# Edge loop of the convolution stage put on a shorter lookahead across all engines, and the node stage's semaphores given one meaning each

A Trainium2 kernel in raw Bass, reviewed for correctness before it was run.

## The reference

~~~python
import numpy as np
import jax
import jax.numpy as jnp
def _softmax(x, axis=-1):
    return jax.nn.softmax(x, axis=axis)
def _gelu(x):
    return jax.nn.gelu(x, approximate=True)
def _silu(x):
    return jax.nn.silu(x)
def _sigmoid(x):
    return jax.nn.sigmoid(x)
def _layernorm(x, axis=-1, eps=1e-05):
    m = jnp.mean(x, axis=axis, keepdims=True)
    v = jnp.var(x, axis=axis, keepdims=True)
    return (x - m) / jnp.sqrt(v + eps)
def _scatter_add(tgt, idx, src, axis=0):
    return tgt.at[idx].add(src)
def _segment_sum(src, seg, n):
    return jax.ops.segment_sum(src, seg, n)
kernel_name = 'mk_gnn_ffn_d1_gnn_r8_bdd047'
def setup_inputs(seed: int=0):
    np.random.seed(seed)
    _w = jnp.asarray
    def _rec_inputs():
        import jax
        import jax.numpy as jnp
        _gk = jax.random.key(seed)
        x = -6.415e-05 + 1 * jax.random.normal(jax.random.fold_in(_gk, 1), (6250, 512), jnp.float32)
        _s = jax.random.randint(jax.random.fold_in(_gk, 2), (50000,), 0, 6250, jnp.int32)
        _d = jax.random.randint(jax.random.fold_in(_gk, 3), (50000,), 0, 6250, jnp.int32)
        _loop = jnp.arange(6250, dtype=jnp.int32)
        src = jnp.concatenate([_s, _d, _loop])
        dst = jnp.concatenate([_d, _s, _loop])
        _o = jnp.argsort(dst, stable=True)
        src = src[_o]
        dst = dst[_o]
        return (x, src, dst)
    x, src, dst = _rec_inputs()
    def _L0_gnn_setup():
        import jax, jax.numpy as jnp
        import numpy as np
        N = 2500
        E = 40000
        LN_EPS = 1e-05
        NEG_SLOPE = 0.2
        def _segment_softmax(logits, seg, num_segments):
            m = jax.ops.segment_max(logits, seg, num_segments=num_segments)
            e = jnp.exp(logits - m[seg])
            s = jax.ops.segment_sum(e, seg, num_segments=num_segments)
            return e / s[seg]
        def _gat_conv(x, src, dst, W, a_s, a_d, b, concat):
            H, C = a_s.shape
            n = x.shape[0]
            h = (x @ W).reshape(n, H, C)
            alpha_s = jnp.einsum('nhc,hc->nh', h, a_s)
            alpha_d = jnp.einsum('nhc,hc->nh', h, a_d)
            logits = jax.nn.leaky_relu(alpha_s[src] + alpha_d[dst], NEG_SLOPE)
            alpha = _segment_softmax(logits, dst, n)
            msg = h[src] * alpha[:, :, None]
            out = jax.ops.segment_sum(msg, dst, num_segments=n)
            out = out.reshape(n, H * C) if concat else out.mean(axis=1)
            return out + b
        def _layer_norm(x, g, beta):
            mu = jnp.mean(x, axis=-1, keepdims=True)
            var = jnp.var(x, axis=-1, keepdims=True)
            return (x - mu) * jax.lax.rsqrt(var + LN_EPS) * g + beta
        def _forward(x, edge_index, W1, a_src1, a_dst1, b1, g1, beta1, W2, a_src2, a_dst2, b2, g2, beta2):
            n = x.shape[0]
            loops = jnp.arange(n, dtype=edge_index.dtype)
            src = jnp.concatenate([edge_index[0], loops])
            dst = jnp.concatenate([edge_index[1], loops])
            x_new = _gat_conv(x, src, dst, W1, a_src1, a_dst1, b1, concat=True)
            x_new = jax.nn.elu(_layer_norm(x_new, g1, beta1))
            x = x + x_new
            x_new = _gat_conv(x, src, dst, W2, a_src2, a_dst2, b2, concat=False)
            x_new = jax.nn.elu(_layer_norm(x_new, g2, beta2))
            return x + x_new
        key = jax.random.key(seed)
        ks = jax.random.split(key, 12)
        d = {}
        d['x'] = jax.random.normal(ks[0], (N, 512), dtype=jnp.float32)
        d['edge_index'] = jax.random.randint(ks[1], (2, E), 0, N, dtype=jnp.int64)
        s = 1.0 / np.sqrt(512.0)
        d['W1'] = jax.random.normal(ks[2], (512, 512), dtype=jnp.float32) * s
        d['a_src1'] = jax.random.normal(ks[3], (8, 64), dtype=jnp.float32) * s
        d['a_dst1'] = jax.random.normal(ks[4], (8, 64), dtype=jnp.float32) * s
        d['b1'] = jnp.zeros((512,), jnp.float32)
        d['g1'] = jnp.ones((512,), jnp.float32)
        d['beta1'] = jnp.zeros((512,), jnp.float32)
        d['W2'] = jax.random.normal(ks[5], (512, 512), dtype=jnp.float32) * s
        d['a_src2'] = jax.random.normal(ks[6], (1, 512), dtype=jnp.float32) * s
        d['a_dst2'] = jax.random.normal(ks[7], (1, 512), dtype=jnp.float32) * s
        d['b2'] = jnp.zeros((512,), jnp.float32)
        d['g2'] = jnp.ones((512,), jnp.float32)
        d['beta2'] = jnp.zeros((512,), jnp.float32)
        return d
    _L0_gnn_all = _L0_gnn_setup()
    _L0_gnn_in = {k: v for k, v in _L0_gnn_all.items() if k in ('W1', 'a_src1', 'a_dst1', 'b1', 'g1', 'beta1', 'W2', 'a_src2', 'a_dst2', 'b2', 'g2', 'beta2')}
    del _L0_gnn_all
    def _L0_ffn_setup():
        import jax, jax.numpy as jnp
        import numpy as np
        B, S, H, E, K, DF, SH = (8, 512, 512, 8, 2, 128, 512)
        key = jax.random.key(seed)
        ks = jax.random.split(key, 10)
        n = lambda i, shape, sc: jax.random.normal(ks[i], shape, jnp.float32) * sc
        return {'hidden_states': n(0, (B, S, H), 1.0), 'gate_w': n(1, (E, H), 0.05), 'w1': n(2, (E, H, DF), 0.05), 'b1': n(3, (E, DF), 0.01), 'w2': n(4, (E, DF, H), 0.05), 'b2': n(5, (E, H), 0.01), 'sw1': n(6, (H, SH), 0.05), 'sb1': n(7, (SH,), 0.01), 'sw2': n(8, (SH, H), 0.05), 'sb2': n(9, (H,), 0.01)}
    _L0_ffn_all = _L0_ffn_setup()
    _L0_ffn_in = {k: v for k, v in _L0_ffn_all.items() if k in ('gate_w', 'w1', 'b1', 'w2', 'b2', 'sw1', 'sb1', 'sw2', 'sb2')}
    del _L0_ffn_all
    return {'x': x, 'src': src, 'dst': dst, 'L0_gnn_W1': _L0_gnn_in['W1'], 'L0_gnn_a_src1': _L0_gnn_in['a_src1'], 'L0_gnn_a_dst1': _L0_gnn_in['a_dst1'], 'L0_gnn_b1': _L0_gnn_in['b1'], 'L0_gnn_g1': _L0_gnn_in['g1'], 'L0_gnn_beta1': _L0_gnn_in['beta1'], 'L0_gnn_W2': _L0_gnn_in['W2'], 'L0_gnn_a_src2': _L0_gnn_in['a_src2'], 'L0_gnn_a_dst2': _L0_gnn_in['a_dst2'], 'L0_gnn_b2': _L0_gnn_in['b2'], 'L0_gnn_g2': _L0_gnn_in['g2'], 'L0_gnn_beta2': _L0_gnn_in['beta2'], 'L0_ffn_gate_w': _L0_ffn_in['gate_w'], 'L0_ffn_w1': _L0_ffn_in['w1'], 'L0_ffn_b1': _L0_ffn_in['b1'], 'L0_ffn_w2': _L0_ffn_in['w2'], 'L0_ffn_b2': _L0_ffn_in['b2'], 'L0_ffn_sw1': _L0_ffn_in['sw1'], 'L0_ffn_sb1': _L0_ffn_in['sb1'], 'L0_ffn_sw2': _L0_ffn_in['sw2'], 'L0_ffn_sb2': _L0_ffn_in['sb2']}
def reference(x, src, dst, L0_gnn_W1, L0_gnn_a_src1, L0_gnn_a_dst1, L0_gnn_b1, L0_gnn_g1, L0_gnn_beta1, L0_gnn_W2, L0_gnn_a_src2, L0_gnn_a_dst2, L0_gnn_b2, L0_gnn_g2, L0_gnn_beta2, L0_ffn_gate_w, L0_ffn_w1, L0_ffn_b1, L0_ffn_w2, L0_ffn_b2, L0_ffn_sw1, L0_ffn_sb1, L0_ffn_sw2, L0_ffn_sb2):
    import jax
    import jax.numpy as jnp
    def _L0_gnn_ref(x, edge_index, W1, a_src1, a_dst1, b1, g1, beta1, W2, a_src2, a_dst2, b2, g2, beta2):
        import jax, jax.numpy as jnp
        import numpy as np
        N = 2500
        E = 40000
        LN_EPS = 1e-05
        NEG_SLOPE = 0.2
        def _segment_softmax(logits, seg, num_segments):
            m = jax.ops.segment_max(logits, seg, num_segments=num_segments)
            e = jnp.exp(logits - m[seg])
            s = jax.ops.segment_sum(e, seg, num_segments=num_segments)
            return e / s[seg]
        def _gat_conv(x, src, dst, W, a_s, a_d, b, concat):
            H, C = a_s.shape
            n = x.shape[0]
            h = (x @ W).reshape(n, H, C)
            alpha_s = jnp.einsum('nhc,hc->nh', h, a_s)
            alpha_d = jnp.einsum('nhc,hc->nh', h, a_d)
            logits = jax.nn.leaky_relu(alpha_s[src] + alpha_d[dst], NEG_SLOPE)
            alpha = _segment_softmax(logits, dst, n)
            msg = h[src] * alpha[:, :, None]
            out = jax.ops.segment_sum(msg, dst, num_segments=n)
            out = out.reshape(n, H * C) if concat else out.mean(axis=1)
            return out + b
        def _layer_norm(x, g, beta):
            mu = jnp.mean(x, axis=-1, keepdims=True)
            var = jnp.var(x, axis=-1, keepdims=True)
            return (x - mu) * jax.lax.rsqrt(var + LN_EPS) * g + beta
        def _forward(x, edge_index, W1, a_src1, a_dst1, b1, g1, beta1, W2, a_src2, a_dst2, b2, g2, beta2):
            n = x.shape[0]
            loops = jnp.arange(n, dtype=edge_index.dtype)
            src = jnp.concatenate([edge_index[0], loops])
            dst = jnp.concatenate([edge_index[1], loops])
            x_new = _gat_conv(x, src, dst, W1, a_src1, a_dst1, b1, concat=True)
            x_new = jax.nn.elu(_layer_norm(x_new, g1, beta1))
            x = x + x_new
            x_new = _gat_conv(x, src, dst, W2, a_src2, a_dst2, b2, concat=False)
            x_new = jax.nn.elu(_layer_norm(x_new, g2, beta2))
            return x + x_new
        return _forward(x, edge_index, W1, a_src1, a_dst1, b1, g1, beta1, W2, a_src2, a_dst2, b2, g2, beta2)
    def _L0_ffn_ref(hidden_states, gate_w, w1, b1, w2, b2, sw1, sb1, sw2, sb2):
        import jax, jax.numpy as jnp
        import numpy as np
        B, S, H, E, K, DF, SH = (8, 512, 512, 8, 2, 128, 512)
        x = hidden_states
        xf = x.reshape(-1, x.shape[-1])
        T = xf.shape[0]
        scores = jax.nn.softmax(xf @ gate_w.T, axis=-1)
        topk_w, topk_i = jax.lax.top_k(scores, K)
        topk_w = topk_w / (topk_w.sum(-1, keepdims=True) + 1e-20)
        combine = jnp.zeros((T, E), xf.dtype).at[jnp.arange(T)[:, None], topk_i].add(topk_w)
        h1 = jax.nn.relu(jnp.einsum('th,ehf->tef', xf, w1) + b1)
        eo = jnp.einsum('tef,efh->teh', h1, w2) + b2
        y = jnp.einsum('te,teh->th', combine, eo)
        shared = jax.nn.relu(xf @ sw1 + sb1) @ sw2 + sb2
        return (y + shared).reshape(x.shape)
    edge_index = jnp.stack([src, dst])
    x = x + _L0_gnn_ref(_layernorm(x, axis=-1), edge_index, L0_gnn_W1, L0_gnn_a_src1, L0_gnn_a_dst1, L0_gnn_b1, L0_gnn_g1, L0_gnn_beta1, L0_gnn_W2, L0_gnn_a_src2, L0_gnn_a_dst2, L0_gnn_b2, L0_gnn_g2, L0_gnn_beta2)
    x = x + _L0_ffn_ref(_layernorm(x, axis=-1)[None], L0_ffn_gate_w, L0_ffn_w1, L0_ffn_b1, L0_ffn_w2, L0_ffn_b2, L0_ffn_sw1, L0_ffn_sb1, L0_ffn_sw2, L0_ffn_sb2)[0]
    return x
_drawn_inputs = setup_inputs
def setup_inputs(seed=0):
    import zlib
    import numpy as np
    out = dict(_drawn_inputs(seed))
    spreads = {'L0_gnn_b1': (0.0, 0.1),
     'L0_gnn_g1': (1.0, 0.2),
     'L0_gnn_beta1': (0.0, 0.1),
     'L0_gnn_b2': (0.0, 0.1),
     'L0_gnn_g2': (1.0, 0.2),
     'L0_gnn_beta2': (0.0, 0.1)}
    factors = {'L0_ffn_b1': 50.441, 'L0_ffn_b2': 8.0, 'L0_ffn_sb1': 8.0, 'L0_ffn_sb2': 8.0}
    for name, (base, spread) in spreads.items():
        noise = np.random.default_rng([zlib.crc32(name.encode()), seed]).standard_normal(out[name].shape)
        drawn = base * np.exp(spread * noise) if base else spread * noise
        out[name] = jnp.asarray(drawn.astype(out[name].dtype))
    for name, factor in factors.items():
        out[name] = (out[name] * factor).astype(out[name].dtype)
    return out
~~~

## The kernel before

This version passed the check below.

Parts that the change does not touch are left out, as marked.

~~~python
from contextlib import ExitStack
import concourse.bass as bass
from concourse import mybir
ALU = mybir.AluOpType
ACT = mybir.ActivationFunctionType
AX = mybir.AxisListType
F32 = mybir.dt.float32
I32 = mybir.dt.int32
BF16 = mybir.dt.bfloat16
P = 128
D = 512
KT = D // P
EPS = 1e-5
SLOPE = 0.2
MAGIC_MINUS = float(0x5F3759DF - (1 << 31) - (1 << 22))
OUTSIDE = 30000.0
SPAN = 60.0
class Steps:
    def __init__(self, eng, sem, base=0):
        self.eng, self.sem, self.base, self.n = eng, sem, base, 0
    def link(self, ins):
        self.n += 1
# ... lines 23 to 27 left out
def gnn_ffn(nc, x, src, dst, W1, a_src1, a_dst1, b1, g1, beta1, W2, a_src2, a_dst2, b2, g2, beta2,
            gate_w, w1, fb1, w2, fb2, sw1, sb1, sw2, sb2, out):
    N = x.shape[0]
    E = src.shape[0]
    H = a_src1.shape[0]
    C = D // H
    NE = gate_w.shape[0]
    NT = -(-N // P)
    LAST = N - (NT - 1) * P
    CG = -(-(E + P) // (P * P))
    CH = P * CG
    NCH = -(-E // P)
    RING = 16
    QMAX = -(-(NCH + NT + 3 * NT) // RING) * 4
    VG = -(-4 * (QMAX + 2) // P)
    QG = -(-(QMAX + 2) // P)
    RW = D + 8
    FG = 3
    assert NT < 256 and int(OUTSIDE) // P >= NT
    assert NCH < CH and LAST > 0 and C * H == D and NE == 8
    with ExitStack() as ctx:
        def sb(name, shape, dt=F32):
            return ctx.enter_context(nc.sbuf_tensor(name, shape, dt))
        def sem(name):
            return ctx.enter_context(nc.semaphore(name))
        banks = [ctx.enter_context(nc.psum_tensor(f"bank{i}", [P, 512], F32)) for i in range(8)]
        acc_ps, nodes_ps, tr_ps, dense_ps, hid0_ps, hid1_ps, crep_ps, small_ps = banks
        edge_tab = nc.dram_tensor("edge_tab", (CH, 2 * P), F32).ap()
        rel_tab = nc.dram_tensor("rel_tab", (VG * P, P), BF16).ap()
        h_tab = [nc.dram_tensor(f"h_tab{i}", (N, RW), F32).ap() for i in (1, 2)]
        x1_tab = nc.dram_tensor("x1_tab", (N, D), F32).ap()
        acc_tab = nc.dram_tensor("acc_tab", (NT * P, RW), F32).ap()
# ... lines 60 to 70 left out
        WA = [sb("WA1", [P, KT, 16]), sb("WA2", [P, KT, 16])]
# ... lines 72 to 80 left out
        AS = sb("AS", [P, NT, 8])
        AD = sb("AD", [P, NT, 8])
        NRb = sb("NRb", [P, NT, 3, 16], BF16)
        ES = sb("ES", [P, NT, 8])
# ... lines 85 to 91 left out
        def setup_stage():
            dstage = ctx_stage.enter_context(nc.sbuf_tensor("dstage", [P, CG * P], I32))
            sstage = ctx_stage.enter_context(nc.sbuf_tensor("sstage", [P, CG * P], I32))
            et = ctx_stage.enter_context(nc.sbuf_tensor("et", [P, CG, 2 * P], F32))
            vt = ctx_stage.enter_context(nc.sbuf_tensor("vt", [P, VG, 2 * P], F32))
            cnt = ctx_stage.enter_context(nc.sbuf_tensor("cnt", [P, 64], F32))
            f = [ctx_stage.enter_context(nc.sbuf_tensor(f"f{i}", [P, 64], F32)) for i in range(8)]
            n_i = [ctx_stage.enter_context(nc.sbuf_tensor(f"n{i}", [P, 64], I32)) for i in range(4)]
            big = ctx_stage.enter_context(nc.sbuf_tensor("big", [P, VG, NT], F32))
            big2 = ctx_stage.enter_context(nc.sbuf_tensor("big2", [P, VG, NT], F32))
            big3 = ctx_stage.enter_context(nc.sbuf_tensor("big3", [P, QG, NT], F32))
            qt = ctx_stage.enter_context(nc.sbuf_tensor("qt", [P, QG], F32))
            qdiag = ctx_stage.enter_context(nc.sbuf_tensor("qdiag", [P, QG * P], F32))
            relb = ctx_stage.enter_context(nc.sbuf_tensor("relb", [P, VG, P], BF16))
            vnum = ctx_stage.enter_context(nc.sbuf_tensor("vnum", [P, VG], F32))
            vt_t = ctx_stage.enter_context(nc.sbuf_tensor("vt_t", [P, VG], F32))
            vt_c = ctx_stage.enter_context(nc.sbuf_tensor("vt_c", [P, VG], F32))
            vt_o = ctx_stage.enter_context(nc.sbuf_tensor("vt_o", [P, VG], F32))
            vt_ci = ctx_stage.enter_context(nc.sbuf_tensor("vt_ci", [P, VG], I32))
            junk = ctx_stage.enter_context(nc.sbuf_tensor("junk", [P, CG * P], BF16))
            dtile = ctx_stage.enter_context(nc.sbuf_tensor("dtile", [P, CG * P], I32))
            dtile_b = ctx_stage.enter_context(nc.sbuf_tensor("dtile_b", [P, CG * P], BF16))
            ab = ctx_stage.enter_context(nc.sbuf_tensor("ab", [P, 4, D], F32))
            gnat = ctx_stage.enter_context(nc.sbuf_tensor("gnat", [NE, D], F32))
            hbn = ctx_stage.enter_context(nc.sbuf_tensor("hbn", [12, P], F32))
            prod = ctx_stage.enter_context(nc.sbuf_tensor("prod", [P, D], F32))
# ... lines 118 to 127 left out
            NVEC = 6
# ... lines 129 to 131 left out
            with nc.Block() as block:
# ... lines 133 to 157 left out
                def _(pool):
                    nc.gpsimd.memset(ones[:], 1.0).then_inc(s_const, 1)
                    nc.gpsimd.memset(zero_b[:], 0.0).then_inc(s_const, 1)
                    nc.gpsimd.iota(iota_n[:], pattern=[[-1, P]], base=0, channel_multiplier=0, allow_small_or_imprecise_dtypes=True).then_inc(s_const, 1)
                    nc.gpsimd.iota(iota_p[:], pattern=[[0, 1]], base=0, channel_multiplier=1, allow_small_or_imprecise_dtypes=True).then_inc(s_const, 1)
                    nc.gpsimd.iota(vnum[:], pattern=[[P, VG]], base=0, channel_multiplier=1, allow_small_or_imprecise_dtypes=True).then_inc(s_const, 1)
                    pool.wait_ge(s_const, 5)
                    nc.gpsimd.affine_select(out=ident[:], in_=ones[:], compare_op=ALU.is_equal, fill=0.0, base=0, pattern=[[1, P]], channel_multiplier=-1).then_inc(s_const, 1)
                    nc.gpsimd.affine_select(out=sel[:], in_=ones[0:NE + 1, :].rearrange("p (a k) -> p a k", a=1).to_broadcast([NE + 1, NE, P]), compare_op=ALU.is_equal, fill=0.0, base=0, pattern=[[1, NE], [0, P]], channel_multiplier=-1).then_inc(s_const, 1)
                    nc.gpsimd.affine_select(out=less[:], in_=ones[:, 0:NE * NE].rearrange("p (a k) -> p a k", a=NE), compare_op=ALU.is_gt, fill=0.0, base=0, pattern=[[1, NE], [-1, NE]], channel_multiplier=0).then_inc(s_const, 1)
                    pool.wait_ge(s_etout, 16)
                    pool.wait_ge(s_vidx, 1)
# ... lines 170 to 265 left out
                def _(pe):
                    m = nc.tensor
                    pe.wait_ge(s_cnt, NT + 1)
                    pe.wait_ge(s_const, 8)
                    m.matmul(small_ps[:, 0:NT + 1], ones[:], cnt[:, 0:NT + 1], start=True, stop=True).then_inc(s_cntps, 1)
                    pe.wait_ge(s_tile, QG)
                    m.matmul(hid0_ps[:, 0:QG * P], ones[:], qdiag[:], start=True, stop=True).then_inc(s_tr, 1)
                    pe.wait_ge(s_rel, VG)
                    for k in range(VG):
# ... lines 275 to 303 left out
        BN = 2 + 8 + 1
        def project_stage():
# ... lines 306 to 313 left out
            KV = BN + 2
            HALF = (NT - 1) // 2
            with nc.Block() as block:
# ... lines 317 to 329 left out
                def _(pool):
                    def store(i, k, n=P):
                        pool.wait_ge(s_ho, 2 * i + k + 1)
                        pool.dma_start(tile_rows(h_tab[0], 2 * i + k, n), ho[k][0:n, :]).then_inc(s_st[k], 16)
                    with pool.Fori(0, HALF) as i:
                        store(i, 0)
# ... lines 336 to 387 left out
                def _(act):
                    a = nc.scalar
                    def copy_t(t, k):
                        act.wait_ge(s_tp, t + 1)
                        need(act, s_mm, t - 1)
                        a.copy(xTs[k][:], tr_ps[:].rearrange("p (k n) -> p k n", k=KT)).then_inc(s_tc, 1)
                    def copy_h(i, k):
                        t = 2 * i + k
# ... lines 396 to 400 left out
                        a.copy(AS[:, bass.ds(t, 1), :], small[:, 0:8].rearrange("p (a h) -> p a h", a=1))
                        a.copy(AD[:, bass.ds(t, 1), :], small[:, 8:16].rearrange("p (a h) -> p a h", a=1)).then_inc(s_ho, 1)
                    def both(i):
                        copy_t(2 * i + 1, 1)
# ... lines 405 to 412 left out
        def reference_stage(c, nh):
# ... lines 414 to 428 left out
            H_ = slice(0, nh)
# ... lines 430 to 454 left out
            with nc.Block() as block:
# ... lines 456 to 461 left out
                def _(pool):
                    def quad(i):
                        pool.wait_ge(s_free, i + 1)
                        nc.gpsimd.tensor_copy(idx[:], srcT[:, bass.ds(4 * i, 4)]).then_inc(s_idx, 1)
                        pool.wait_ge(s_idx, i + 1)
                        pool.sem_inc(s_tk, 1)
                        for k in range(4):
                            nc.gpsimd.indirect_dma_start(rows[:, k, :], None, h_tab[c],
                                                         bass.IndirectOffsetOnAxis(ap=idx[:, k:k + 1], axis=0)).then_inc(s_rows, 16)
                        pool.wait_ge(s_rows, 64 * i + 64)
                        pool.sem_inc(s_tk, 1)
                    each_quad(pool, quad)
                @block.sync
                def _(sp):
                    def quad(i):
                        sp.wait_ge(s_free, i + 1)
                        sp.dma_start(relB[:], rel_tab[bass.ds(4 * i, 4), :].rearrange("(a v) e -> a (v e)", a=1).to_broadcast([P, 4 * P])).then_inc(s_rel, 16)
# ... lines 479 to 482 left out
                def _(pe):
                    def quad(i):
                        for h in range(nh):
                            pe.wait_ge(s_diag, nh * i + h + 1)
                            nc.tensor.matmul(acc_ps[:], ones[:], diag[:], start=True, stop=True).then_inc(s_rep, 1)
                    each_quad(pe, quad)
                @block.vector
                def _(dve):
                    v = nc.vector
                    dve.sem_inc(s_free, 1)
                    def quad(i):
                        tile = dve.value_load(quad_tile[0:1, bass.ds(i, 1)], min_val=0, max_val=NT - 1)
                        st = Steps(dve, s_r, KM * i + K0)
                        dve.wait_ge(s_rel, 16 * i + 16)
                        st.link(v.tensor_scalar(masked[:], relB[:], iota_p[:], None, ALU.is_equal))
                        st.link(v.tensor_scalar(pen[:], masked[:], 1.0, 1e38, ALU.subtract, ALU.mult))
                        dve.wait_ge(s_rows, 64 * i + 64)
                        for h in range(nh):
                            for k in range(4):
# ... lines 502 to 533 left out
        def conv_stage(c, nh):
# ... lines 535 to 547 left out
            ST = sbs(n("ST"), [P, 4, P], BF16)
            S = [sbs(n(f"S{k}_"), [P, P]) for k in range(4)]
# ... lines 550 to 555 left out
            HW = RW // 2
            acc_banks = ((acc_ps, small_ps), (tr_ps, dense_ps))
            HALF = (NT - 1) // 2
# ... lines 559 to 573 left out
            with nc.Block() as block:
                @block.gpsimd
                def _(pool):
# ... lines 577 to 595 left out
                                landed(i, q - 1)
                    indices(0, 0)
                    turn(0)
                    with pool.Fori(1, turns) as i:
                        turn(i)
                    landed(turns, -1)
                    pool.sem_inc(s_rows, 1)
                @block.sync
                def _(sp):
                    pairs = 2 * sp.value_load(q_end[0:1, NT + 1:NT + 2], min_val=2, max_val=QMAX // 4)
                    def pair(i):
                        for k in range(2):
                            need(sp, s_ST, 2 * i + k - 1)
# ... lines 609 to 618 left out
                def _(dve):
                    v = nc.vector
                    KQ = 3
                    def front(u):
                        dve.wait_ge(s_rel, u + 1)
                        need(dve, s_adE, u)
                        v.tensor_scalar(ST[:].rearrange("p v e -> p (v e)"), relB[:, bass.ds(u % 2, 1), :].rearrange("p a k -> p (a k)"), iota_p[:], None, ALU.is_equal).then_inc(s_ST, 1)
                    def logits(u):
                        st = Steps(dve, s_pv, KQ * u)
                        slot = (u % 4) * 4
                        adE = nodes_ps[:, 0:64].rearrange("p (v k) -> p v k", v=4)
                        dve.wait_ge(s_adE, u + 1)
                        dve.wait_ge(s_rows, u + 1)
                        st.link(v.tensor_tensor(z1[:, :, 0:nh], rows[:, bass.ds(slot, 4), D:D + nh], adE[:, :, 0:nh], ALU.add))
                        st.link(v.scalar_tensor_tensor(z2[:, :, 0:nh], z1[:, :, 0:nh], SLOPE, z1[:, :, 0:nh], ALU.mult, ALU.max))
                        st.link(v.tensor_tensor(z3[:, :, 0:nh], z2[:, :, 0:nh], adE[:, :, nh:2 * nh], ALU.subtract))
                        assert st.n == KQ
                        v.tensor_scalar(z4[:, :, 0:nh], z3[:, :, 0:nh], 0.0, None, ALU.min).then_inc(s_z, 1)
                    def quad(u):
                        slot = (u % 4) * 4
                        dve.wait_ge(s_e, u + 1)
                        logits(u + 1)
                        front(u + 2)
                        for k in range(4):
                            dve.wait_ge(s_main, 4 * u + k + 1 + RING - 4)
                            e_k = e_s[:, bass.ds(u % 2, 1), k, 0:nh].rearrange("p a h -> p (a h)")
                            if first:
                                v.tensor_tensor(heads(msg[k][:, 0:D]), heads(rows[:, bass.ds(slot + k, 1), 0:D].rearrange("p a n -> p (a n)")),
                                                spread(e_k), ALU.mult).then_inc(s_msg, 1)
                            else:
                                v.tensor_scalar(S[k][:], iota_n[:], relN[:, bass.ds(4 * u + k, 1)], e_k, ALU.is_equal, ALU.mult).then_inc(s_msg, 1)
                    if first:
                        dve.sem_inc(s_msg, RING)
                    front(0)
                    logits(0)
                    front(1)
                    def tile(i, k):
                        a, b = bounds(dve, 2 * i + k)
                        with dve.Fori(a, b) as u:
                            quad(u)
                    tiles(dve, tile)
                @block.scalar
                def _(act):
                    a_ = nc.scalar
                    def squares(u):
                        need(act, s_S, 4 * u)
                        for k in range(4):
                            a_.activation(sq[:, k, :], iota_n[:], ACT.Square, bias=relN[:, bass.ds(4 * u + k, 1)], scale=-1.0).then_inc(s_sq, 1)
                    def weights(u):
                        act.wait_ge(s_z, u + 1)
                        act.wait_ge(s_main, 4 * u - 4 + RING)
                        if first:
                            a_.activation(e_w[:], z4[:], ACT.Exp)
                        a_.activation(e_s[:, bass.ds(u % 2, 1), :, 0:nh].rearrange("p a v h -> p (a v) h"), z4[:, :, 0:nh], ACT.Exp).then_inc(s_e, 1)
                    def quad(u):
                        if first:
                            act.wait_ge(s_sq, 4 * u + 4)
                            act.wait_ge(s_e, u + 1)
                            for k in range(4):
                                act.wait_ge(s_main, 4 * u + k + 1 + RING - 4)
                                a_.copy(msg[k][:, D:RW], e_w[:, k, :])
                                a_.activation(S[k][:], sq[:, k, :], ACT.Relu, bias=ones[:, 0:1], scale=-1.0).then_inc(s_S, 1)
                            squares(u + 1)
                        weights(u + 1)
                    def evacuate(i, k):
                        t = 2 * i + k
                        act.wait_ge(s_main, act_end[k] * 4 + RING)
                        need(act, s_acc[k], 16 * i)
                        for half, bank in enumerate(acc_banks[k]):
                            a_.copy(accS[k][:, half * HW:(half + 1) * HW], bank[:, 0:HW]).then_inc(s_evac, 1)
                        act.wait_ge(s_evac, 2 * t + 2)
                        act.dma_start(tile_rows(acc_tab, t), accS[k][:]).then_inc(s_acc[k], 16)
# ... lines 691 to 697 left out
                            evacuate(i, 0)
                        elif not (isinstance(i, int) and i == 0):
                            evacuate(i - 1, 1)
                        act_end[k] = b
                    if first:
                        squares(0)
                    weights(0)
                    tiles(act, tile)
                    evacuate(HALF, 0)
                    act.wait_ge(s_acc[0], 16 * (HALF + 1))
                    act.wait_ge(s_acc[1], 16 * HALF)
                @block.tensor
                def _(pe):
                    m = nc.tensor
                    pe.sem_inc(s_main, RING)
                    def front(u):
                        tq = pe.value_load(quad_tile[0:1, bass.ds(u, 1)], min_val=0, max_val=NT - 1)
                        pe.wait_ge(s_ST, u + 1)
                        for k in range(4):
                            for part in range(3):
                                ins = m.matmul(nodes_ps[:, 16 * k:16 * k + 2 * nh], ST[:, k, :], NRb[:, bass.ds(tq, 1), part, 0:2 * nh].rearrange("p a k -> p (a k)"),
                                               start=(part == 0), stop=(part == 2), skip_group_check=True)
                        ins.then_inc(s_adE, 1)
                    def quad(u, banks):
                        front(u + 2)
                        for k in range(4):
                            pe.wait_ge(s_msg, 4 * u + k + 1 + (RING if first else 0))
                            if first:
                                pe.wait_ge(s_S, 4 * u + k + 1)
                            for half, bank in enumerate(banks):
                                cols = slice(half * HW, (half + 1) * HW)
                                rhs = msg[k][:, cols] if first else rows[:, bass.ds((u % 4) * 4 + k, 1), cols].rearrange("p a n -> p (a n)")
                                ins = m.matmul(bank[:, 0:HW], S[k][:], rhs, start=False, stop=False, skip_group_check=True)
                            ins.then_inc(s_main, 1)
                    front(0)
                    front(1)
                    def tile(i, k):
                        a, b = bounds(pe, 2 * i + k)
                        need(pe, s_evac, 2 * (2 * i + k - 1))
                        for bank in acc_banks[k]:
                            m.matmul(bank[:, 0:HW], zero_b[:, 0:P], zero_b[:, 0:HW], start=True, stop=False, skip_group_check=True)
                        with pe.Fori(a, b) as u:
                            quad(u, acc_banks[k])
                    tiles(pe, tile)
        def node_stage(c, nh):
            first = c == 0
            DEN = D if first else D + 1
            bias, gain, shift = (vecs[:, 3 * c + i, :] for i in range(3))
            n = lambda w: f"{w}{c + 1}"
            first_only = ("node_h_made", "node_h_copied")
            second_only = ("residual_summed", "x_normed", "gate_made", "combine_made", "combine_transposed", "combine_copied",
                           "hidden_relu", "weights_spread", "hidden_weighted", "ffn_made", "out_made", "x2_stats_made")
            (s_v, s_nn, s_norm, s_y, s_el, s_mid, s_xl, s_tp, s_tc, s_mm, s_ho, s_g, s_gz, s_ge, s_cw, s_ct,
             s_ctc, s_hid, s_relu, s_crep, s_hs, s_fo, s_out, s_x2n, s_hs0,
             s_own, s_sum, s_pl) = (None if w in (second_only if first else first_only) else sem(n(w)) for w in (
                 "node_vector_steps", "node_stats_made", "normed", "affine_made", "elu_parts_made", "x_new_made",
                 "x_normed", "x_transposed", "node_xT_copied", "node_h_made", "node_h_copied", "gate_made",
                 "gate_shifted", "gate_exp_made", "combine_made", "combine_transposed", "combine_copied",
                 "hidden_made", "hidden_relu", "weights_spread", "hidden_weighted", "ffn_made", "out_made",
                 "x2_stats_made", "xn_or_relu_made", "own_loop_made", "residual_summed", "pool_steps"))
            s_in = [sem(n("node_inputs_even")), sem(n("node_inputs_odd"))]
            s_res = [sem(n("residual_even")), sem(n("residual_odd"))]
            s_sa = [sem(n("node_store_even")), sem(n("node_store_odd"))]
            s_sb = [sem(n("node_h_store_even")), sem(n("node_h_store_odd"))] if first else None
            two = lambda name, w: [sbs(n(f"{name}{k}_"), [P, w]) for k in range(2)]
            ac, ht, xt = two("ac", RW), two("ht", RW), two("xt", D)
            x1t = None if first else two("x1t", D)
            B1, B2 = two("B1", D), two("B2", D)
            NM, Y, RP, EX, XN = two("NM", D), two("Y", D), two("RP", D), two("EX", D), two("XN", D)
# ... lines 767 to 771 left out
            if not first:
                XL = sbs(n("XL"), [P, D])
# ... lines 774 to 778 left out
                OUT = two("OUT", D)
            small8 = sbs(n("den8"), [P, 2, 8])
            LAGS = 2
            HALF = (NT - 1) // 2
# ... lines 783 to 801 left out
            with nc.Block() as block:
                @block.sync
                def _(sp):
# ... lines 805 to 809 left out
                    def load_residual(t, i, k):
                        r = size(t)
                        need(sp, s_mid, t - 1)
                        sp.dma_start(xt[k][0:r, :], tile_rows(x, t, r)).then_inc(s_res[k], 16)
                        if not first:
                            sp.dma_start(x1t[k][0:r, :], tile_rows(x1_tab, t, r)).then_inc(s_res[k], 16)
                    def step(i, k):
# ... lines 817 to 819 left out
                        if not first and (it := at(i, k, LAGS)):
                            t, j, kk = it
                            r = size(t)
                            sp.wait_ge(s_out, t + 1)
                            sp.dma_start(tile_rows(out, t, r), OUT[kk][0:r, :]).then_inc(s_sa[kk], 16)
                    load_sums(0, 0, 0)
# ... lines 826 to 831 left out
                def _(pool):
                    g_ = nc.gpsimd
                    def own_loop(t, j, k):
                        pool.wait_ge(s_in[k], 32 * (j + 1))
                        need(pool, s_nn, t - 1)
                        own = ES[:, bass.ds(t, 1), 0:nh].rearrange("p a h -> p (a h)")
                        g_.tensor_tensor(heads(B1[k][:]), heads(ht[k][:, 0:D]), spread(own), ALU.mult).then_inc(s_own, 1)
                    def affine(t, j, k):
                        pool.wait_ge(s_norm, t + 1)
                        g_.tensor_tensor(NM[k][:], NM[k][:], gain, ALU.mult).then_inc(s_pl, 1)
                        pool.wait_ge(s_pl, t + 1)
                        g_.tensor_tensor(Y[k][:], NM[k][:], shift, ALU.add).then_inc(s_y, 1)
                    def residual(t, j, k):
                        pool.wait_ge(s_res[k], 32 * (j + 1))
                        g_.tensor_tensor(xt[k][:], xt[k][:], x1t[k][:], ALU.add).then_inc(s_sum, 1)
                    def step(i, k):
                        if it := at(i, k, -1):
# ... lines 849 to 855 left out
                NS = 5 + BN if nh == 1 else 6 + BN
                K_NEW = NS
                K_AFTER = 1 if first else 1 + BN
                K_GATE = 0 if first else 15
                KS = K_NEW + K_AFTER + K_GATE
                @block.vector
                def _(dve):
                    v = nc.vector
                    def new(st, t, j, k):
# ... lines 865 to 867 left out
                        st.link(v.reciprocal(small8[:, 1, 0:nh], small8[:, 0, 0:nh]))
                        dve.wait_ge(s_own, t + 1)
                        st.link(v.tensor_tensor(B2[k][:], B1[k][:], ac[k][:, 0:D], ALU.add))
                        if nh == 1:
# ... lines 872 to 878 left out
                    def after(st, t, j, k):
                        dve.wait_ge(s_el, t + 1)
                        st.link(v.scalar_tensor_tensor(NM[k][:], EX[k][:], -1.0, RP[k][:], ALU.add, ALU.add))
                        if first:
                            need(dve, s_sa[k], 16 * j)
                            v.tensor_tensor(X1[k][:], NM[k][:], XN[k][:], ALU.add).then_inc(s_mid, 1)
                            return
                        need(dve, s_out, t - 1)
                        dve.wait_ge(s_sum, t + 1)
                        v.tensor_tensor(X1[k][:], NM[k][:], xt[k][:], ALU.add).then_inc(s_mid, 1)
                        dve.wait_ge(s_mid, t + 1)
                        mean, rstd, sh = bn_steps(st, X1[k][:], 8)
                        v.tensor_copy(sm2[k][:, 0:1], rstd).then_inc(s_x2n, 1)
                        v.tensor_copy(sm2[k][:, 1:2], sh).then_inc(s_x2n, 1)
                    def gate(st, t, j, k):
                        dve.wait_ge(s_g, t + 1)
                        g = crep_ps[:, 0:NE]
                        st.link(v.tensor_reduce(sm[:, 16:17], g, AX.X, ALU.max))
                        v.tensor_scalar(g8[:, 0, :], g, sm[:, 16:17], None, ALU.subtract).then_inc(s_gz, 1)
                        dve.wait_ge(s_ge, t + 1)
                        st.link(v.tensor_reduce(sm[:, 17:18], g8[:, 1, :], AX.X, ALU.add))
                        st.link(v.reciprocal(sm[:, 18:19], sm[:, 17:18]))
# ... lines 901 to 916 left out
                    def weigh(t, g):
                        dve.wait_ge(s_relu, FG * t + g + 1)
                        dve.wait_ge(s_crep, (FG - 1) * t + g)
                        hv = hs[:, g % 2].rearrange("p j n -> p (j n)")
                        v.tensor_tensor(hv, hv, crep_ps[:], ALU.mult).then_inc(s_hs, 1)
                    def output(t, j, k):
                        dve.wait_ge(s_fo, t + 1)
                        need(dve, s_sa[k], 16 * j)
                        v.tensor_tensor(OUT[k][:], X1[k][:], dense_ps[:], ALU.add).then_inc(s_out, 1)
                    def step(i, k):
                        st = Steps(dve, s_v, (count[0] if isinstance(i, int) else KS * (2 * i + k - 4) + count[1]))
# ... lines 928 to 952 left out
                def _(act):
                    a_ = nc.scalar
                    def norm(t, j, k):
                        act.wait_ge(s_nn, t + 1)
                        a_.activation(NM[k][:], B2[k][:], ACT.Identity, bias=smn[k][:, 1:2], scale=smn[k][:, 0:1]).then_inc(s_norm, 1)
                    def elu(t, j, k):
                        act.wait_ge(s_y, t + 1)
                        a_.activation(RP[k][:], Y[k][:], ACT.Relu).then_inc(s_gz if first else s_hs0, 1)
                        a_.activation(B2[k][:], Y[k][:], ACT.Relu, scale=-1.0).then_inc(s_ge if first else s_ct0, 1)
                        act.wait_ge(s_ge if first else s_ct0, t + 1)
                        if first:
                            act.wait_ge(s_res[k], 16 * (j + 1))
                            sv = stats[:, bass.ds(t, 1), :].rearrange("p a k -> p (a k)")
                            a_.activation(XN[k][:], xt[k][:], ACT.Identity, bias=sv[:, 0:1], scale=sv[:, 1:2]).then_inc(s_hs0, 1)
                        a_.activation(EX[k][:], B2[k][:], ACT.Exp, scale=-1.0).then_inc(s_el, 1)
                    def copy_t(t, j, k):
                        act.wait_ge(s_tp, t + 1)
                        a_.copy(xT[k][:], tr_ps[:].rearrange("p (k n) -> p k n", k=KT)).then_inc(s_tc, 1)
                    def copy_h(t, j, k):
                        act.wait_ge(s_mm, t + 1)
# ... lines 973 to 975 left out
                        a_.copy(AS[:, bass.ds(t, 1), 0:1].rearrange("p a h -> p (a h)"), small_ps[:, 0:1])
                        a_.copy(AD[:, bass.ds(t, 1), 0:1].rearrange("p a h -> p (a h)"), small_ps[:, 1:2]).then_inc(s_ho, 1)
                        r = size(t)
                        act.wait_ge(s_mid, t + 1)
                        act.dma_start(tile_rows(x1_tab, t, r), X1[k][0:r, :]).then_inc(s_sa[k], 16)
                        act.wait_ge(s_ho, t + 1)
                        act.dma_start(tile_rows(h_tab[1], t, r), ho[k][0:r, :]).then_inc(s_sb[k], 16)
                    def norm2(t, j, k):
                        act.wait_ge(s_x2n, 2 * t + 2)
                        need(act, s_tp, t)
                        a_.activation(XL[:], X1[k][:], ACT.Identity, bias=sm2[k][:, 1:2], scale=sm2[k][:, 0:1]).then_inc(s_xl, 1)
                    def relus(t, g):
                        act.wait_ge(s_hid, FG * t + g + 1)
                        if g < 2:
                            need(act, s_fo if g == 0 else s_hs1, t)
                        else:
                            act.wait_ge(s_h0u, t + 1)
                        for q in range(4):
                            ins = a_.activation(hs[:, g % 2, q, :], (hid0_ps, hid1_ps)[g % 2][:, q * P:(q + 1) * P], ACT.Relu, bias=hb[:, 4 * g + q:4 * g + q + 1])
                        ins.then_inc(s_relu, 1)
                    def step(i, k):
                        before, mid, late = at(i, k, 0), at(i, k, 1), at(i, k, 2)
                        if not first:
                            if late:
                                relus(late[0], 0)
                                relus(late[0], 1)
                                act.wait_ge(s_ct, late[0] + 1)
                                a_.copy(ctr[late[2]][:], small_ps[0:NE + 1, 0:P]).then_inc(s_ctc, 1)
                            if mid:
                                elu(*mid)
# ... lines 1006 to 1012 left out
                            if mid:
                                act.wait_ge(s_gz, mid[0] + 1)
                                a_.activation(g8[:, 1, :], g8[:, 0, :], ACT.Exp).then_inc(s_ge, 1)
                            return
                        if before:
                            norm(*before)
                            elu(*before)
                        if late:
                            copy_h(*late)
                        if mid:
                            copy_t(*mid)
                    if first:
                        for k in range(2):
                            a_.copy(ho[k][:, D:RW], ones[:, 0:8]).then_inc(s_hid, 1)
                        act.wait_ge(s_hid, 2)
                    steps(act, step)
                @block.tensor
                def _(pe):
                    m = nc.tensor
                    def turn(t, k):
                        src_t = X1[k] if first else XL
# ... lines 1034 to 1046 left out
                    def hidden(t, k, g):
                        need(pe, s_relu, FG * t + (0 if g == 0 else -1 if g == 1 else 1))
                        for j in range(4):
                            for q in range(KT):
                                w = sw1_s[:, q, j * P:(j + 1) * P] if g == 0 else w1_s[:, q, 4 * (g - 1) + j, :]
                                ins = m.matmul((hid0_ps, hid1_ps)[g % 2][:, j * P:(j + 1) * P], w, xT[k][:, q, :], start=(q == 0), stop=(q == KT - 1), skip_group_check=True)
                        ins.then_inc(s_hid, 1)
                    def spread_weights(t, k, g):
                        if g == 1:
                            pe.wait_ge(s_ctc, t + 1)
                        else:
                            pe.wait_ge(s_hs, (FG - 1) * t + 1)
                        for j in range(4):
                            ins = m.matmul(crep_ps[:, j * P:(j + 1) * P], sel[:, 4 * (g - 1) + j, :], ctr[k][:], start=True, stop=True, skip_group_check=True)
                        ins.then_inc(s_crep, 1)
                    def output(t, g):
                        if g == 0:
                            pe.wait_ge(s_relu, FG * t + 1)
                            need(pe, s_out, t)
                        else:
                            pe.wait_ge(s_hs, (FG - 1) * t + g)
                        for j in range(4):
                            w = sw2_s[:, j, :] if g == 0 else w2_s[:, 4 * (g - 1) + j, :]
                            ins = m.matmul(dense_ps[:], hs[:, g % 2, j, :], w, start=(g == 0 and j == 0), stop=(g == 2 and j == 3))
                        ins.then_inc((s_h0u, s_hs1, s_fo)[g], 1)
                    def step(i, k):
                        before, mid, late = at(i, k, 0), at(i, k, 1), at(i, k, 2)
# ... lines 1074 to 1096 left out
                        if mid:
                            t2, k2 = mid[0], mid[2]
                            pe.wait_ge(s_tc, t2 + 1)
                            if late:
                                pe.wait_ge(s_hs, (FG - 1) * t + 2)
                            for j in range(KT):
                                ins = m.matmul(crep_ps[:, 0:NE], xT[k2][:, j, :], gateT[:, j, :], start=(j == 0), stop=(j == KT - 1))
                            ins.then_inc(s_g, 1)
                    steps(pe, step)
        s_stats, s_ct0, s_hs1, s_h0u = (sem(n) for n in ("row_stats_made", "minus_relu_made", "hidden1_used", "hidden0_used"))
        with ExitStack() as ctx_stage:
            setup_stage()
        stages = [(project_stage,), (reference_stage, 0, H), (conv_stage, 0, H), (node_stage, 0, H),
                  (reference_stage, 1, 1), (conv_stage, 1, 1), (node_stage, 1, 1)]
        for stage, *args in stages:
            with ExitStack() as ctx_stage:
                def sbs(name, shape, dt=F32):
                    return ctx_stage.enter_context(nc.sbuf_tensor(name, shape, dt))
                stage(*args)
_INS = ["x", "src", "dst"] + ["L0_gnn_" + n for n in ("W1", "a_src1", "a_dst1", "b1", "g1", "beta1", "W2", "a_src2", "a_dst2", "b2", "g2", "beta2")] \
    + ["L0_ffn_" + n for n in ("gate_w", "w1", "b1", "w2", "b2", "sw1", "sb1", "sw2", "sb2")]
def kernel(**inputs):
# ... lines 1119 to 1124 left out
    for name in _INS:
        a = _np.ascontiguousarray(inputs[name])
        arrays[f"in_{name}_dram"] = a
        args.append(nc.dram_tensor(f"in_{name}_dram", a.shape, _mybir.dt.from_np(a.dtype), kind="ExternalInput").ap())
    shape = tuple(inputs["x"].shape)
    args.append(nc.dram_tensor("out_0_dram", shape, _mybir.dt.float32, kind="ExternalOutput").ap())
# ... lines 1131 to 1134 left out
~~~

## The change

The convolution stage used to compute the attention logits and weights of quad u+1 while the messages of quad u were built, with the node-term selection running two quads ahead. This version computes logits, exponentials and messages of the same quad in one loop body and keeps the selection (`front`) one quad ahead, so the prologues shrink and the surplus `s_rows` increment goes. In the node stage, semaphores that meant different things in the two convolutions (`s_gz`, `s_ge`, `s_hs0`, `s_hid`) become separate semaphores, and the kernel-wide ones (`s_ct0`, `s_hs1`, `s_h0u`) become semaphores of the node stage, each created only in the stage that uses it.

~~~diff
--- before.py
+++ after.py
@@ -598,9 +598,8 @@
                     turn(0)
                     with pool.Fori(1, turns) as i:
                         turn(i)
                     landed(turns, -1)
-                    pool.sem_inc(s_rows, 1)
                 @block.sync
                 def _(sp):
                     pairs = 2 * sp.value_load(q_end[0:1, NT + 1:NT + 2], min_val=2, max_val=QMAX // 4)
                     def pair(i):
@@ -622,9 +621,9 @@
                     def front(u):
                         dve.wait_ge(s_rel, u + 1)
                         need(dve, s_adE, u)
                         v.tensor_scalar(ST[:].rearrange("p v e -> p (v e)"), relB[:, bass.ds(u % 2, 1), :].rearrange("p a k -> p (a k)"), iota_p[:], None, ALU.is_equal).then_inc(s_ST, 1)
-                    def logits(u):
+                    def quad(u):
                         st = Steps(dve, s_pv, KQ * u)
                         slot = (u % 4) * 4
                         adE = nodes_ps[:, 0:64].rearrange("p (v k) -> p v k", v=4)
                         dve.wait_ge(s_adE, u + 1)
@@ -633,13 +632,10 @@
                         st.link(v.scalar_tensor_tensor(z2[:, :, 0:nh], z1[:, :, 0:nh], SLOPE, z1[:, :, 0:nh], ALU.mult, ALU.max))
                         st.link(v.tensor_tensor(z3[:, :, 0:nh], z2[:, :, 0:nh], adE[:, :, nh:2 * nh], ALU.subtract))
                         assert st.n == KQ
                         v.tensor_scalar(z4[:, :, 0:nh], z3[:, :, 0:nh], 0.0, None, ALU.min).then_inc(s_z, 1)
-                    def quad(u):
-                        slot = (u % 4) * 4
+                        front(u + 1)
                         dve.wait_ge(s_e, u + 1)
-                        logits(u + 1)
-                        front(u + 2)
                         for k in range(4):
                             dve.wait_ge(s_main, 4 * u + k + 1 + RING - 4)
                             e_k = e_s[:, bass.ds(u % 2, 1), k, 0:nh].rearrange("p a h -> p (a h)")
                             if first:
@@ -649,10 +645,8 @@
                                 v.tensor_scalar(S[k][:], iota_n[:], relN[:, bass.ds(4 * u + k, 1)], e_k, ALU.is_equal, ALU.mult).then_inc(s_msg, 1)
                     if first:
                         dve.sem_inc(s_msg, RING)
                     front(0)
-                    logits(0)
-                    front(1)
                     def tile(i, k):
                         a, b = bounds(dve, 2 * i + k)
                         with dve.Fori(a, b) as u:
                             quad(u)
@@ -663,24 +657,22 @@
                     def squares(u):
                         need(act, s_S, 4 * u)
                         for k in range(4):
                             a_.activation(sq[:, k, :], iota_n[:], ACT.Square, bias=relN[:, bass.ds(4 * u + k, 1)], scale=-1.0).then_inc(s_sq, 1)
-                    def weights(u):
+                    def quad(u):
                         act.wait_ge(s_z, u + 1)
                         act.wait_ge(s_main, 4 * u - 4 + RING)
                         if first:
                             a_.activation(e_w[:], z4[:], ACT.Exp)
                         a_.activation(e_s[:, bass.ds(u % 2, 1), :, 0:nh].rearrange("p a v h -> p (a v) h"), z4[:, :, 0:nh], ACT.Exp).then_inc(s_e, 1)
-                    def quad(u):
                         if first:
                             act.wait_ge(s_sq, 4 * u + 4)
                             act.wait_ge(s_e, u + 1)
                             for k in range(4):
                                 act.wait_ge(s_main, 4 * u + k + 1 + RING - 4)
                                 a_.copy(msg[k][:, D:RW], e_w[:, k, :])
                                 a_.activation(S[k][:], sq[:, k, :], ACT.Relu, bias=ones[:, 0:1], scale=-1.0).then_inc(s_S, 1)
                             squares(u + 1)
-                        weights(u + 1)
                     def evacuate(i, k):
                         t = 2 * i + k
                         act.wait_ge(s_main, act_end[k] * 4 + RING)
                         need(act, s_acc[k], 16 * i)
@@ -700,9 +692,8 @@
                             evacuate(i - 1, 1)
                         act_end[k] = b
                     if first:
                         squares(0)
-                    weights(0)
                     tiles(act, tile)
                     evacuate(HALF, 0)
                     act.wait_ge(s_acc[0], 16 * (HALF + 1))
                     act.wait_ge(s_acc[1], 16 * HALF)
@@ -718,9 +709,9 @@
                                 ins = m.matmul(nodes_ps[:, 16 * k:16 * k + 2 * nh], ST[:, k, :], NRb[:, bass.ds(tq, 1), part, 0:2 * nh].rearrange("p a k -> p (a k)"),
                                                start=(part == 0), stop=(part == 2), skip_group_check=True)
                         ins.then_inc(s_adE, 1)
                     def quad(u, banks):
-                        front(u + 2)
+                        front(u + 1)
                         for k in range(4):
                             pe.wait_ge(s_msg, 4 * u + k + 1 + (RING if first else 0))
                             if first:
                                 pe.wait_ge(s_S, 4 * u + k + 1)
@@ -729,9 +720,8 @@
                                 rhs = msg[k][:, cols] if first else rows[:, bass.ds((u % 4) * 4 + k, 1), cols].rearrange("p a n -> p (a n)")
                                 ins = m.matmul(bank[:, 0:HW], S[k][:], rhs, start=False, stop=False, skip_group_check=True)
                             ins.then_inc(s_main, 1)
                     front(0)
-                    front(1)
                     def tile(i, k):
                         a, b = bounds(pe, 2 * i + k)
                         need(pe, s_evac, 2 * (2 * i + k - 1))
                         for bank in acc_banks[k]:
@@ -743,19 +733,21 @@
             first = c == 0
             DEN = D if first else D + 1
             bias, gain, shift = (vecs[:, 3 * c + i, :] for i in range(3))
             n = lambda w: f"{w}{c + 1}"
-            first_only = ("node_h_made", "node_h_copied")
-            second_only = ("residual_summed", "x_normed", "gate_made", "combine_made", "combine_transposed", "combine_copied",
+            first_only = ("node_h_made", "node_h_copied", "x_layer_norm_made", "ones_set")
+            second_only = ("residual_summed", "gate_shifted", "gate_exp_made", "hidden_made", "shared_hidden_used", "experts03_used",
+                           "x_normed", "gate_made", "combine_made", "combine_transposed", "combine_copied",
                            "hidden_relu", "weights_spread", "hidden_weighted", "ffn_made", "out_made", "x2_stats_made")
             (s_v, s_nn, s_norm, s_y, s_el, s_mid, s_xl, s_tp, s_tc, s_mm, s_ho, s_g, s_gz, s_ge, s_cw, s_ct,
-             s_ctc, s_hid, s_relu, s_crep, s_hs, s_fo, s_out, s_x2n, s_hs0,
-             s_own, s_sum, s_pl) = (None if w in (second_only if first else first_only) else sem(n(w)) for w in (
+             s_ctc, s_hid, s_relu, s_crep, s_hs, s_fo, s_out, s_x2n, s_xln,
+             s_own, s_sum, s_pl, s_rp, s_mr, s_ones, s_h0u, s_hs1) = (None if w in (second_only if first else first_only) else sem(n(w)) for w in (
                  "node_vector_steps", "node_stats_made", "normed", "affine_made", "elu_parts_made", "x_new_made",
                  "x_normed", "x_transposed", "node_xT_copied", "node_h_made", "node_h_copied", "gate_made",
                  "gate_shifted", "gate_exp_made", "combine_made", "combine_transposed", "combine_copied",
                  "hidden_made", "hidden_relu", "weights_spread", "hidden_weighted", "ffn_made", "out_made",
-                 "x2_stats_made", "xn_or_relu_made", "own_loop_made", "residual_summed", "pool_steps"))
+                 "x2_stats_made", "x_layer_norm_made", "own_loop_made", "residual_summed", "pool_steps",
+                 "relu_made", "minus_relu_made", "ones_set", "shared_hidden_used", "experts03_used"))
             s_in = [sem(n("node_inputs_even")), sem(n("node_inputs_odd"))]
             s_res = [sem(n("residual_even")), sem(n("residual_odd"))]
             s_sa = [sem(n("node_store_even")), sem(n("node_store_odd"))]
             s_sb = [sem(n("node_h_store_even")), sem(n("node_h_store_odd"))] if first else None
@@ -956,15 +948,15 @@
                         act.wait_ge(s_nn, t + 1)
                         a_.activation(NM[k][:], B2[k][:], ACT.Identity, bias=smn[k][:, 1:2], scale=smn[k][:, 0:1]).then_inc(s_norm, 1)
                     def elu(t, j, k):
                         act.wait_ge(s_y, t + 1)
-                        a_.activation(RP[k][:], Y[k][:], ACT.Relu).then_inc(s_gz if first else s_hs0, 1)
-                        a_.activation(B2[k][:], Y[k][:], ACT.Relu, scale=-1.0).then_inc(s_ge if first else s_ct0, 1)
-                        act.wait_ge(s_ge if first else s_ct0, t + 1)
+                        a_.activation(RP[k][:], Y[k][:], ACT.Relu).then_inc(s_rp, 1)
+                        a_.activation(B2[k][:], Y[k][:], ACT.Relu, scale=-1.0).then_inc(s_mr, 1)
+                        act.wait_ge(s_mr, t + 1)
                         if first:
                             act.wait_ge(s_res[k], 16 * (j + 1))
                             sv = stats[:, bass.ds(t, 1), :].rearrange("p a k -> p (a k)")
-                            a_.activation(XN[k][:], xt[k][:], ACT.Identity, bias=sv[:, 0:1], scale=sv[:, 1:2]).then_inc(s_hs0, 1)
+                            a_.activation(XN[k][:], xt[k][:], ACT.Identity, bias=sv[:, 0:1], scale=sv[:, 1:2]).then_inc(s_xln, 1)
                         a_.activation(EX[k][:], B2[k][:], ACT.Exp, scale=-1.0).then_inc(s_el, 1)
                     def copy_t(t, j, k):
                         act.wait_ge(s_tp, t + 1)
                         a_.copy(xT[k][:], tr_ps[:].rearrange("p (k n) -> p k n", k=KT)).then_inc(s_tc, 1)
@@ -1022,10 +1014,10 @@
                         if mid:
                             copy_t(*mid)
                     if first:
                         for k in range(2):
-                            a_.copy(ho[k][:, D:RW], ones[:, 0:8]).then_inc(s_hid, 1)
-                        act.wait_ge(s_hid, 2)
+                            a_.copy(ho[k][:, D:RW], ones[:, 0:8]).then_inc(s_ones, 1)
+                        act.wait_ge(s_ones, 2)
                     steps(act, step)
                 @block.tensor
                 def _(pe):
                     m = nc.tensor
@@ -1102,9 +1094,9 @@
                             for j in range(KT):
                                 ins = m.matmul(crep_ps[:, 0:NE], xT[k2][:, j, :], gateT[:, j, :], start=(j == 0), stop=(j == KT - 1))
                             ins.then_inc(s_g, 1)
                     steps(pe, step)
-        s_stats, s_ct0, s_hs1, s_h0u = (sem(n) for n in ("row_stats_made", "minus_relu_made", "hidden1_used", "hidden0_used"))
+        s_stats = sem("row_stats_made")
         with ExitStack() as ctx_stage:
             setup_stage()
         stages = [(project_stage,), (reference_stage, 0, H), (conv_stage, 0, H), (node_stage, 0, H),
                   (reference_stage, 1, 1), (conv_stage, 1, 1), (node_stage, 1, 1)]
~~~

## The check

The check is the build for the chip, then a run in the instruction-level simulator with its race detector on. The run must end, and the outputs must be finite and agree with the reference within bounds. The ways it can end:

A. it passes
B. a data race: two accesses to the same memory (SBUF, PSUM or DRAM) that nothing orders, a PSUM bank conflict among them
C. a semaphore race: a wait that different increments can meet, or an increment or clear that is not ordered with a wait and can change what the wait sees
D. deadlock or hang: instructions wait on each other for ever, whether the build finds the cycle, the simulator stops, or the run times out
E. NaN or inf turns up in an output or on the way
F. wrong values: finite, but they differ from the reference by more than the check allows
G. a read of memory that was never written or still holds another tile's data, or an access out of bounds
H. the build refuses the kernel: no space, an operand or instruction that the hardware rules do not allow, or a check of the builder such as low-precision accumulation
I. the chip stops the program with an error

## The review, before the run

Q is the total number of quads. The risk lies in the edge loop, where four engines changed together.

**Cycle check.**
- DVE `quad(u)` needs `s_adE` u+1 and `s_rows` u+1, then runs `front(u + 1)`, then waits for `s_e` u+1.
- `s_adE` u+1 comes from PE `front(u)`, issued in the prologue or in PE `quad(u-1)`.
- PE `front(u + 1)` needs `s_ST` u+2, which DVE gives before it blocks on `s_e`.
- ACT `quad(u)` needs `s_z` u+1, given before that same wait, and `s_main` 4u-4+RING, which is quad u-2 finished.
- PE messages then need `s_msg` and `s_S` of the same quad. No edge points forward.
- At u=0, ACT waits for 12 while `s_main` starts at 16.

**Tile boundary.** PE tile t needs tile t-2 evacuated. ACT evacuates that before its own quads of tile t, and no longer needs anything of tile t first. Safe.

**`nodes_ps`, single buffer.** PE `front(u+1)` overwrites what logits u read. The reads are in the z1 and z3 steps, which `st.link` chains. The `ST` write that raises `s_ST` to u+2 follows on the same queue, and PE waits for it. This also keeps the two engines off the same bank at once.

**`ST`, single buffer.** `need(dve, s_adE, u)` inside `front(u+1)` asks for u+1, so PE has read the old contents.

**`z4`, single buffer.** DVE `quad(u+1)` rewrites it after `quad(u)` waited for `s_e` u+1. That increment sits on the second of the two ACT reads of `z4`.

**`e_s`, two slots.** The `s_main` wait means the messages of u-2 are consumed.

**`e_w`, single buffer.** The copies still follow `act.wait_ge(s_e, u + 1)`. The next write follows `squares(u+1)`, whose `s_S` wait covers the earlier copies.

**`msg` and `S`.** Waits at 4u+k+1+RING-4 are unchanged and mean quad u-1's k-th product is done.

**`rows`.** Logits u precede messages u on DVE, so a reuse rule based on messages or products also covers the logits read.

**Counts at the end.**
- The largest `s_rows` wait was Q+1, for `logits(Q)`, which is why Pool added one. It is now Q, met by the final `landed(turns, -1)`. No other visible wait uses it.
- `s_ST` ends at Q+1 instead of Q+2. PE needs Q+1 for `front(Q)`. If SP has a tail pair, its largest demand is 2·pairs+1-1 = Q.
- `s_rel` is waited for up to Q+1. Its unit steps cannot come straight from a DMA, which must add a multiple of 16, so SP observes the landing itself. The last surplus load then does not dangle.
- `s_pv` advances 3 per quad from base `KQ * u`.

**Node-stage semaphores.**
- Targets and names both count 33 and line up in order.
- Conv 1 creates 33-17 = 16 and conv 2 creates 33-4 = 29. With `s_stats` the total is 46. Before it was 16+26+4 = 46, so the pool is no tighter.
- `s_mr` rises once per tile against `act.wait_ge(s_mr, t + 1)`. `s_ones` gets two against 2.
- `s_rp` and `s_xln` have no visible waiter. DVE uses `s_el`, on a later ACT instruction, as before.
- `s_gz`, `s_ge`, `s_hid`, `s_h0u` and `s_hs1` are None in conv 1. Every visible use is on the second-only path.

**Shapes, indices, numerics.** Operands and arithmetic are the same. Lookahead indices into `relB` and `quad_tile` shrink by one. No new region is read, and the stale-row read by `logits(Q)` disappears.

**Least trust.** The unseen tail of the SP loader and of Pool's `turn` comes first: a wait there sized for `s_ST` = Q+2 would hang. Second is an unseen line still naming `s_hs0` or `s_ct0`, which would stop the build. Neither is suggested by the visible code.

A 89%, B 3%, C 1%, D 3%, E 0.5%, F 1%, G 0.5%, H 1.5%, I 0.5%

Forecast: A.

## The result

The version passed the check.

## Why

The whole version was built and run once and passed. No run with a part left out is shown, so the slips named below are traced from the code and were not run. Q is the number of quads.

**DVE and ACT within one trip.** DVE now waits for the exponentials of the same quad it has just prepared. ACT `quad(u)` starts with `act.wait_ge(s_z, u + 1)`. DVE `quad(u)` reaches the `z4` instruction, which increments `s_z`, before it reaches `dve.wait_ge(s_e, u + 1)`.

In the version before, that `s_e` wait was the first wait of DVE `quad`. This was safe because the logits of u had been made a trip earlier or in the prologue. Had it stayed first in the merged body, DVE would hold at `s_e` and ACT at `s_z` on the first trip (not run).

**PE and DVE on the selection.** PE `quad(u)` opens with `front(u + 1)`, which waits for `s_ST` u+2. DVE raises it in its own `front(u + 1)`, placed before the `s_e` wait. What DVE needs from PE for that is `s_adE` u+1, and PE gives it in the prologue or in `quad(u-1)`.

DVE calls `front` Q+1 times, and the largest PE wait is Q+1, in `front(Q)`. Had PE kept `front(u + 2)` and its second prologue call, its last trip would wait for Q+2 and hang (not run). Had ACT kept its closing `weights(u+1)`, its last trip would wait for `s_z` Q+1 against Q increments (not run).

**`nodes_ps` and `ST`, one buffer each.** The `z1` and `z3` steps read `nodes_ps` through `adE` and are linked ahead of `z4`. The `ST` write comes later on the same queue, and PE overwrites `nodes_ps` only after that write's increment. In the other direction, `need(dve, s_adE, u)` inside `front(u + 1)` asks for u+1, which means PE has read the old `ST`.

**`z4`, `e_s` and `e_w`.**
- DVE rewrites `z4` in `quad(u+1)`, after the `s_e` wait of `quad(u)`.
- `act.wait_ge(s_main, 4 * u - 4 + RING)` means quads 0 to u-2 are multiplied. With RING = 16, u = 2 needs 20, the preload plus four products, so the two `e_s` slots suffice.
- `e_w` is rewritten only after `squares(u + 1)`, whose `s_S` wait for 4u+4 follows all four copies.

**End of the loop.** The removed `pool.sem_inc(s_rows, 1)` served `logits(Q)`, which waited for Q+1. The largest visible wait is now Q. Had `logits` kept its lookahead while the increment was removed, DVE would have waited for one increment too many (not run).

**Tile boundary.** PE tile t waits for 2(t-1) increments of `s_evac`, which covers tiles 0 to t-2. ACT evacuates t-2 before its quads of t, and in the visible code nothing in tile t-1 now waits for work of tile t beyond the selection that DVE makes in advance and the `relB` load behind it.

**Node semaphores.** The 33 targets match 33 names in order. `s_mr` gets one increment per tile against t+1, and `s_ones` gets two against 2. A built line still naming `s_hs0` or `s_ct0` would have failed the build, so the pass rules that out.

**Not settled.** The Pool `turn` code, the SP loader tail and the `Steps` body are left out above. That their waits fit follows from the pass on this input, not from lines a reader can check. Other graphs were not run, and no timing is shown.

## On a chip

No chip run is shown. In the first convolution the `e_w` write carries no increment: the copies rely on `s_e`, raised by the next ACT instruction, so they assume that its completion covers the earlier write. The Trainium skill ("VectorE: DVE Perf Modes") reports stale same-engine reads measured on trn2 where no semaphore stands between two consecutive Vector instructions, and says that one Vector instruction between them removes it. Here the `e_s` instruction and a wait for it stand between the write and the copies. That page does not measure this ScalarE case, which is unchanged from the version before, so the simulator pass alone does not prove it.

## The review in hindsight

The forecast was right. The deciding step was the cycle check, which put the DVE, PE and ACT queues in code order and noted that `s_ST` u+2 and `s_z` u+1 are both given before DVE blocks on `s_e`, so "No edge points forward." The end counts then closed another way to hang: `s_rows` Q against Q, and `s_ST` Q+1 against Q+1.

The review also recomputed the count of the semaphore groups that the change touches, 46 before and after, and matched the 33 names to their targets. The two places it trusted least were both in lines left out above, and the pass closed them for this input.

Two points are thin without being wrong. The phrase "the second of the two ACT reads" of `z4` fits only the first convolution, since the second has one read. The reuse of `z1` to `z3` across trips was not discussed. The linked steps and the `s_e` wait order it: `s_e` u+1 can only come after `z4` of u has finished reading `z3`.

## What to carry to other kernels

When a pipelined loop's lookahead is shortened, redo three things on every engine together: the prologue calls, the index inside the loop, and the surplus increments that fed the last lookahead. Compare the largest wait with the total of increments on the final trip, because a lookahead left longer on one engine can show up there. Then recheck each buffer whose reuse was ordered by a wait or an instruction that moved.

When work that was done a trip ahead moves into the trip that uses it, check that each engine gives what its partner needs before it waits for that partner. A wait that was safe as the first wait of the old body may have to move below the new producer.
